# A change to a kernel

A Trainium2 kernel in raw Bass. Each change is traced through the code before it is run; then its result is given, and at the end why.

## The inputs

The reference program's inputs, by name, type and shape:

~~~text
L0_attn_a_x: float32 [4, 1024, 256]
L0_attn_a_norm_w: float32 [256]
L0_attn_a_in_proj_w: float32 [1024, 256]
L0_attn_a_conv_w: float32 [512, 1, 4]
L0_attn_a_conv_b: float32 [512]
L0_attn_a_x_proj_w: float32 [48, 512]
L0_attn_a_dt_proj_w: float32 [512, 16]
L0_attn_a_dt_proj_b: float32 [512]
L0_attn_a_A_log: float32 [512, 16]
L0_attn_a_D_param: float32 [512]
L0_attn_a_out_proj_w: float32 [256, 512]
L0_attn_b_wq: float32 [256, 256]
L0_attn_b_wk: float32 [256, 256]
L0_attn_b_wv: float32 [256, 256]
L0_attn_b_wo: float32 [256, 256]
L0_attn_b_Aq: float32 [256, 8]
L0_attn_b_Bq: float32 [8, 256]
L0_attn_b_Av: float32 [256, 8]
L0_attn_b_Bv: float32 [8, 256]
L0_ffn_fast_b: float32 [16, 16]
L0_ffn_w_fc: float32 [1024, 256]
L0_ffn_w_proj: float32 [256, 1024]
L0_ffn_u: float32 [1024, 16]
L0_ffn_v: float32 [16, 256]
L0_ffn_gate: float32 []
L1_attn_a_W_qkv: float32 [768, 256]
L1_attn_a_b_qkv: float32 [768]
L1_attn_b_ln1_w: float32 [256]
L1_attn_b_ln1_b: float32 [256]
L1_attn_b_q_w: float32 [256, 256]
L1_attn_b_q_b: float32 [256]
L1_attn_b_k_w: float32 [256, 256]
L1_attn_b_k_b: float32 [256]
L1_attn_b_v_w: float32 [256, 256]
L1_attn_b_v_b: float32 [256]
L1_attn_b_o_w: float32 [256, 256]
L1_attn_b_o_b: float32 [256]
L1_attn_b_ln2_w: float32 [256]
L1_attn_b_ln2_b: float32 [256]
L1_attn_b_fc_w: float32 [1024, 256]
L1_attn_b_fc_b: float32 [1024]
L1_attn_b_proj_w: float32 [256, 1024]
L1_attn_b_proj_b: float32 [256]
L1_ffn_gate_w: float32 [256, 8]
L1_ffn_gate_bias: float32 [8]
L1_ffn_w_gate: float32 [8, 256, 128]
L1_ffn_w_up: float32 [8, 256, 128]
L1_ffn_w_down: float32 [8, 128, 256]
L1_ffn_sw_gate: float32 [256, 256]
L1_ffn_sw_up: float32 [256, 256]
L1_ffn_sw_down: float32 [256, 256]
~~~

## The kernel

This version passes the check below. Parts that the changes do not touch are left out, as marked.

~~~python
from contextlib import ExitStack
import numpy as np
import concourse.bass as bass
from concourse import mybir
from concourse.alu_op_type import AluOpType as ALU
F32 = mybir.dt.float32
BF16 = mybir.dt.bfloat16
ACT = mybir.ActivationFunctionType
AX = mybir.AxisListType
P = 128
B, L, D = 4, 1024, 256
T = B * L
TILES = T // P
GT = 4
G = TILES // GT
GN = GT * P
KD = D // P
EPS = 1e-5
HID = 1024
HB = HID // P
class Ctx:
# ... lines 22 to 24 left out
        self.ident = self.keep("ident", [P, P])
        self.prepared = {}
        self.x_loaded = [nc.alloc_semaphore(f"x_loaded{i}") for i in range(3)]
    def keep(self, name, shape, dt=F32):
        return self.stack.enter_context(self.nc.sbuf_tensor(name, shape, dt))
# ... lines 30 to 33 left out
class Local:
# ... lines 35 to 45 left out
    def sb(self, name, shape, dt=F32):
        return self.stack.enter_context(self.nc.sbuf_tensor(f"{self.stage}_{name}", shape, dt))
    def ps(self, name, shape, dt=F32):
        return self.stack.enter_context(self.nc.psum_tensor(f"{self.stage}_{name}", shape, dt))
    def sem(self, name):
        self.sems.append(self.nc.alloc_semaphore(f"{self.stage}_{name}"))
        return self.sems[-1]
class Norm:
# ... lines 54 to 56 left out
        self.mv = s.sb("moments", [P, GT, 2])
        self.ve = s.sb("var_eps", [P, GT])
        self.rstd = s.sb("rstd", [P, GT])
        self.half = s.sb("minus_half", [P, GT])
# ... lines 61 to 73 left out
    def moments(self, dve, g):
        for j in range(GT):
            dve.bn_stats(self.st[:, j, :], self.c.x_tile(self.tile(g, j))).then_inc(self.stats_ready, 1)
        dve.wait_ge(self.stats_ready, g * GT + GT)
        dve.sem_inc(self.stats_seen, 1)
        for j in range(GT):
            dve.bn_aggr(self.mv[:, j, :], self.st[:, j, :]).then_inc(self.moments_ready, 1)
    def pool_prologue(self, pool):
        pool.memset(self.half[:, :], -0.5).then_inc(self.half_ready, 1)
        pool.memset(self.eps[:, :], EPS).then_inc(self.half_ready, 1)
        pool.wait_ge(self.half_ready, 2)
    def power(self, pool, g):
# ... lines 86 to 88 left out
        pool.tensor_tensor(self.rstd[:, :], self.ve[:, :], self.half[:, :], ALU.pow).then_inc(self.rstd_ready, 1)
    def normalise(self, dve, g, first=False):
        dve.wait_ge(self.rstd_ready, g + 1)
        if not first:
            dve.wait_ge(self.xn_used, g)
        for j in range(GT):
            dve.tensor_scalar(self.xn[:, j, :], self.c.x_tile(self.tile(g, j)), self.mv[:, j, 0:1],
                              self.rstd[:, j:j + 1], ALU.subtract, ALU.mult).then_inc(self.xn_ready, 1)
    def transposes(self, pe, g, first=False):
        pe.wait_ge(self.xn_ready, g * GT + GT)
        if not first:
            pe.wait_ge(self.xT_ready, g * KD)
        for k in range(KD):
            for j in range(GT):
                mm = pe.transpose(self.trp[:, k, j * P:(j + 1) * P], self.xn[:, j, k * P:(k + 1) * P],
                                  self.c.ident[:, :])
        mm.then_inc(self.xn_used, 1)
    def copy_out(self, act, g, gemms_done=None, count=None):
        act.wait_ge(self.xn_used, g + 1)
        if gemms_done is not None:
            act.wait_ge(gemms_done, count)
        for k in range(KD):
            act.copy(self.xT[:, k, :], self.trp[:, k, :]).then_inc(self.xT_ready, 1)
class TwiceNorm(Norm):
# ... lines 113 to 121 left out
    def power(self, pool, g):
# ... lines 123 to 130 left out
        pool.tensor_tensor(self.r2[:, :], self.v2e[:, :], self.half[:, :], ALU.pow).then_inc(self.r2_ready, 1)
    def normalise(self, dve, g, z_of, first=False):
        dve.wait_ge(self.rstd_ready, g + 1)
        for j in range(GT):
            dve.tensor_scalar(z_of(j), self.c.x_tile(self.tile(g, j)), self.mv[:, j, 0:1],
                              self.rstd[:, j:j + 1], ALU.subtract, ALU.mult).then_inc(self.z_ready, 1)
        dve.wait_ge(self.r2_ready, g + 1)
        if not first:
            dve.wait_ge(self.xn_used, g)
        for j in range(GT):
            dve.wait_ge(self.z_ready, g * GT + j + 1)
            dve.tensor_scalar(self.xn[:, j, :], z_of(j), self.r2[:, j:j + 1], None, ALU.mult).then_inc(self.xn_ready, 1)
# ... lines 143 to 152 left out
def stage_mamba(c):
    nc = c.nc
    bc = nc.dram_tensor("mamba_bc", (2 * NS, T), F32, kind="Internal").ap()
    with Local(c, "mamba") as s:
        banks = s.ps("banks", [P, 8, 512])
        norm = TwiceNorm(c, s, trp=banks[:, 6:8, :])
# ... lines 159 to 184 left out
        S = {n: s.sem(n) for n in names.split()}
        START = {"z_added": 2, "relu_ready": 1, "bc_stored": 16, "h_ready": AHEAD, "hc_ready": AHEAD, "hc_used": CB,
                 "skip_ready": CB, "yg_ready": CB, "out_used": 4, "out_filled": 2, "delta_ready": CB}
        def sem(n):
            return S[n]
# ... lines 190 to 195 left out
        with nc.Block() as block:
            @block.sync
            def _(sp):
# ... lines 199 to 207 left out
                def store(g):
                    sp.wait_ge(sem("xd_ready"), g + 1)
                    sp.dma_start(bc[:, bass.ds(g * GN, GN)], xd[DTR:XD, :]).then_inc(sem("bc_stored"), 16)
                def loads(g, after):
                    sp.wait_ge(sem("bc_stored"), g * 16 + 16 + START["bc_stored"])
                    for st in range(NS):
# ... lines 214 to 216 left out
                        sp.dma_start(bcs[:, st % 4, :, :], src.to_broadcast((P, 2, GN))).then_inc(sem(f"bc_loaded{st % 4}"), 16)
# ... lines 218 to 222 left out
            def _(pe):
                def front(g, n):
                    if n == 5:
                        pe.wait_ge(sem("relu_ready"), g * CB + 1)
# ... lines 227 to 266 left out
                def group(g, v, before, after):
                    for n in range(N):
                        sums(g, n)
                        if before and n in OUT_AT:
                            output(g - 1, 1 - v, OUT_AT.index(n))
                        if after:
                            front(g + 1, n)
                            front_end(g + 1, 1 - v, n)
# ... lines 275 to 286 left out
            def _(pool):
                norm.pool_prologue(pool)
                def inputs(g, v, n):
# ... lines 290 to 296 left out
                    pool.wait_ge(sem("h_ready"), g * N + n + 1 + AHEAD - CB)
                    pool.tensor_tensor(dBu[:, k, :], du[:, v, k, :], bcs[:, st % 4, 0, :], ALU.mult).then_inc(sem("dBu_ready"), 1)
                def group(g, v, before, after):
                    for n in range(N):
                        inputs(g, v, n)
                        if after and n == 4:
                            norm.power(pool, g + 1)
                        if after and n in (14, 18):
                            add_z(g + 1, (n - 14) // 4)
# ... lines 306 to 315 left out
            def _(act):
                def front(g, v, n, first=False):
                    if n == 9:
                        norm.copy_out(act, g, *(() if first else (sem("hp_filled"), g * 8)))
                    if n in COPY_AT:
# ... lines 321 to 323 left out
                        act.copy(xi[:, i, PAD:PAD + GN], banks[:, FB[i], :]).then_inc(sem("hp_used"), 1)
# ... lines 325 to 333 left out
                    if n == 44:
                        act.wait_ge(sem("xp_filled"), g + 1)
                        act.wait_ge(sem("bc_stored"), g * 16 + 16)
                        act.copy(xd[0:XD, :], banks[0:XD, 6, :]).then_inc(sem("xd_ready"), 1)
                    if 50 <= n < 54:
# ... lines 339 to 345 left out
                        act.activation(delta[:, v, k, :], banks[:, FB[(k + 1) % 4], :], ACT.Relu, bias=chan[:, k, 5:6])\
                           .then_inc(sem("relu_ready"), 1)
                    if n == 54:
                        for k in range(CB):
                            act.wait_ge(sem("abs_ready"), g * CB + k + 1)
                            act.activation(ex[:, k, :], ex[:, k, :], ACT.Exp, scale=-1.0).then_inc(sem("exp_ready"), 1)
# ... lines 352 to 355 left out
                def decay(g, v, n):
# ... lines 357 to 359 left out
                    act.wait_ge(sem("h_ready"), g * N + n + 1)
                    act.activation(dA[:, n % AHEAD, :], delta[:, v, k, :], ACT.Exp, scale=a_neg[:, k, st:st + 1])\
                       .then_inc(sem("dA_ready"), 1)
                def group(g, v, before, after):
                    for n in range(N):
                        decay(g, v, n)
                        if after:
                            front(g + 1, 1 - v, n)
# ... lines 368 to 372 left out
                group_loop(act, group)
            @block.vector
            def _(dve):
                STEPS = TAPS - 1
                def front(g, v, n, first=False):
                    if n == 0:
                        norm.moments(dve, g)
                    if n == 2:
# ... lines 381 to 384 left out
                        else:
                            dve.tensor_copy(xi[:, :, 0:PAD], xi[:, :, GN:GN + PAD]).then_inc(sem("carry_ready"), 1)
                    if n == 3:
                        dve.wait_ge(sem("z_added"), g * 2 + 2)
                        norm.normalise(dve, g, lambda j: zt[:, j, :], first=first)
                    for k, j in ((k, n - CONV_AT[k]) for k in range(CB) if CONV_AT[k] <= n < CONV_AT[k] + TAPS):
                        src = xi[:, k, j:j + GN]
# ... lines 392 to 397 left out
                        else:
                            dve.wait_ge(sem("conv_step"), (g * CB + k) * STEPS + j)
                            ins = dve.scalar_tensor_tensor(u[:, v, k, :], src, chan[:, k, j:j + 1], u[:, v, k, :],
# ... lines 401 to 406 left out
                def scan(g, v, n):
# ... lines 408 to 415 left out
                    dve.tensor_tensor_scan(h[:, n % AHEAD, :], dA[:, n % AHEAD, :], dBu[:, k, :],
                                           0.0 if v == 0 else h_end[:, st, k:k + 1], ALU.mult, ALU.add).then_inc(sem("h_ready"), 1)
                def times_c(g, n):
                    st, k = n // CB, n % CB
                    dve.wait_ge(sem("h_ready"), g * N + n + 1 + START["h_ready"])
                    dve.wait_ge(sem("hc_used"), g * N + n + 1)
                    dve.tensor_tensor(hc[:, k, :], h[:, n % AHEAD, :], bcs[:, st % 4, 1, :], ALU.mult).then_inc(sem("hc_ready"), 1)
                def keep_end(g, st):
                    dve.wait_ge(sem("h_ready"), g * N + st * CB + CB + START["h_ready"])
                    at = (st % 2) * CB
                    dve.tensor_copy(h_end[:, st, :], h[:, at:at + CB, GN - 1]).then_inc(sem("h_end_ready"), 1)
# ... lines 427 to 434 left out
                def add(g, i):
                    dve.wait_ge(sem("out_filled"), g * 2 + i + 1 + START["out_filled"])
                    at = c.x_pair(g * 2 + i)
                    dve.tensor_tensor(at, banks[:, 4 + i, :], at, ALU.add).then_inc(sem("out_used"), 1)
                def group(g, v, before, after):
# ... lines 440 to 456 left out
                for n in ("z_added", "relu_ready", "h_ready", "hc_ready", "hc_used", "skip_ready", "yg_ready", "out_used",
# ... lines 458 to 461 left out
                dve.wait_ge(sem("loaded"), 16 * 7)
                for k in range(KD):
                    dve.tensor_scalar(win[:, k, :], win[:, k, :], nw[:, k:k + 1], None, ALU.mult).then_inc(sem("w_ready"), 1)
                dve.wait_ge(sem("a_ready"), 1)
                dve.tensor_scalar(a_neg[:, :, :], a_log[:, :, :], -1.0, None, ALU.mult).then_inc(sem("a_ready"), 1)
                dve.wait_ge(c.x_loaded[0], 16)
                for n in range(N):
                    front(0, 0, n, first=True)
                dve.wait_ge(c.x_loaded[1], 16 * B)
                group_loop(dve, group)
                skip(G - 1, 1)
                for k in range(CB):
                    gate(G - 1, 1, k)
                for i in range(2):
                    add(G - 1, i)
RANK = 16
# ... lines 478 to 485 stand in the diff
        scale = s.sb("scale", [P, HB + KD])
        half = s.sb("half", [P, HB + KD])
        nhalf = s.sb("nhalf", [P, HB + KD])
        hi = s.sb("hi", [P, (HB + KD), HID])
        uT = s.sb("uT", [RANK, HID])
        fb = s.sb("fb", [RANK, RANK])
# ... lines 492 to 502 stand in the diff
            @block.sync
            def _(sp):
                sp.dma_start(wfc[:, :, :], c.ins["w_fc"].rearrange("(b p) d -> p b d", p=P)).then_inc(loaded, 16)
                sp.dma_start(wpr[:, :, :], c.ins["w_proj"].rearrange("(b p) d -> p b d", p=P)).then_inc(loaded, 16)
                sp.dma_start(uT[:, :], c.ins["uT"]).then_inc(small_loaded, 16)
                sp.dma_start(fb[:, :], c.ins["fast_b"]).then_inc(small_loaded, 16)
                sp.dma_start(v[:, :], c.ins["v"]).then_inc(small_loaded, 16)
                sp.dma_start(gate[:, :], c.ins["gate"].to_broadcast((RANK, 1))).then_inc(small_loaded, 16)
# ... lines 511 to 517 stand in the diff
                    done += last - first
                    dve.wait_ge(step, done)
                    at = slice(first, last)
                    dve.tensor_scalar(scale[:, at], scale[:, at], 1.0 / n, EPS, ALU.mult, ALU.max).then_inc(step, 1)
                    dve.wait_ge(step, done + 1)
                    dve.tensor_scalar(half[:, at], scale[:, at], 0.5, None, ALU.mult).then_inc(step, 1)
                    dve.tensor_scalar(nhalf[:, at], scale[:, at], -0.5, None, ALU.mult).then_inc(step, 1)
                    done += 3
# ... lines 526 to 544 stand in the diff
                for n in range(2):
                    mm = pe.matmul(pu[:, n, :], fb[:, :], uT[:, n * 512:(n + 1) * 512], start=True, stop=True)
                mm.then_inc(uf_ready, 1)
                pe.wait_ge(uf_scaled, 1)
                pe.wait_ge(tern_ready, HB)
                for k in range(KD):
                    for n in range(2):
                        for b in range(4):
                            pe.matmul(pw[:, 2 * k + n, b * P:(b + 1) * P], wfc[:, 4 * n + b, k * P:(k + 1) * P],
                                      c.ident[:, :], start=(b == 0), stop=False, skip_group_check=True)
                        mm = pe.matmul(pw[:, 2 * k + n, :], v[:, k * P:(k + 1) * P], ufT[:, n * 512:(n + 1) * 512],
                                       start=False, stop=True, skip_group_check=True)
                        mm.then_inc(tr_ready, 1)
                pe.wait_ge(tern_ready, HB + KD)
                for b in range(0, HB, 2):
                    pe.wait_ge(tr_used, b // 2 + 1)
                    for i in range(2):
                        for k in range(KD):
# ... lines 563 to 568 stand in the diff
                    act.wait_ge(tr_ready, i + 1)
                    act.copy(w1T[:, i // 2, (i % 2) * 512:(i % 2 + 1) * 512], pw[:, i, :]).then_inc(tr_used, 1)
# ... lines 571 to 619 stand in the diff
                norm.power(pool, 0)
                with pool.Fori(1, G) as g:
# ... lines 622 to 664 stand in the diff
KS = PARTS * AD
KM = KS + 2
Q_TILES = L // P
CHUNKS = 12
HG = 4
VP = 32
ST = 3
LORA_SCALE = 4.0
LORA_R = 8
def stage_attn(c):
    nc = c.nc
    with Local(c, "attn") as s:
        banks = s.ps("banks", [P, 8, 512])
        norm = Norm(c, s, trp=banks[:, 0:2, :])
        w = s.sb("w", [P, KD, 3 * D])
        wo = s.sb("wo", [P, KD, D])
# ... lines 681 to 702 left out
        oT = (s.sb("oT", [P, KD, GN]), rb[:, :, :, :].rearrange("p a h d -> p (a h d)").rearrange("p (k n) -> p k n", k=KD))
        names = ("loaded lora_filled w_ready qkv_filled qp_used roped r_ready p1_ready r1_ready p2_ready p3_ready dup_ready "
                 "stT_filled evac_act evac_dve sa_filled sa_used max_ready part_ready m_ready mt_filled mt_copied "
                 "m_loaded st_filled exp_ready pv_done vh_ready ov_ready ot_filled rec_ready o_used oT_filled oT_ready y_ready y_used consts zeroed parts_seen")
        S = {n: s.sem(n) for n in names.split()}
        def sem(n):
            return S[n]
        START = {"qp_used": 2, "p3_ready": 2, "r_ready": 2, "r1_ready": 2, "evac_act": 1, "evac_dve": 1, "sa_used": 2,
                 "exp_ready": ST + 2 * CHUNKS, "pv_done": ST + HG * CHUNKS, "vh_ready": 1, "ov_ready": 2, "ot_filled": 2,
                 "mt_copied": 1, "m_loaded": 16, "o_used": 1, "oT_ready": 1, "y_used": 1}
# ... lines 713 to 716 left out
        STEPS = [(kt, half, max(kt * P, half * 512), (half + 1) * 512 - max(kt * P, half * 512))
                 for kt in range(Q_TILES) for half in range(kt // GT, 2)]
        A_CHUNKS = [(qt, half, at, size) for qt in reversed(range(Q_TILES)) for half, (at, size) in enumerate(chunks(qt))]
        def head_loop(engine, body):
            body(0, 0, 0)
            with engine.Fori(0, HG - 1) as hh:
                for j in range(1, HG):
                    body(hh * HG + j, hh, j)
                body(hh * HG + HG, hh + 1, 0)
            for h in range(AH - HG + 1, AH):
                body(h, h // HG, h % HG)
        with nc.Block() as block:
            @block.sync
            def _(sp):
# ... lines 731 to 739 left out
                with sp.Fori(0, B) as b:
                    with sp.Fori(0, AH) as h:
# ... lines 742 to 744 left out
            def _(pe):
                def project(b, t):
                    at, j = 2 + 2 * (t % 2), t % GT
                    pe.wait_ge(sem("qp_used"), b * Q_TILES + t + 1)
                    for n, size, bank in ((0, 512, at), (512, 256, at + 1)):
                        for k in range(KD):
                            mm = pe.matmul(banks[:, bank, 0:size], norm.xT[:, k, j * P:(j + 1) * P], w[:, k, n:n + size],
# ... lines 752 to 767 left out
                def scores_q(b, h, i):
                    qt, half, at, size = A_CHUNKS[i]
                    pe.wait_ge(sem("sa_used"), (b * AH + h) * CHUNKS + i + 1)
                    diag = at + size == (qt + 1) * P
                    mm = pe.matmul(banks[:, i % 2, 0:size], qT[0:KS, bass.ds(h, 1), qt * P:(qt + 1) * P],
                                   kT[0:KS, bass.ds(h, 1), at:at + size], start=True, stop=not diag, skip_group_check=True)
                    if diag:
                        mm = pe.matmul(banks[:, i % 2, size - P:size], causal[:, 2, :], causal[:, 0, :],
                                       start=False, stop=True, skip_group_check=True)
                    mm.then_inc(sem("sa_filled"), 1)
                def scores_k(b, h, i):
                    H = b * AH + h
                    kt, _, at, size = STEPS[i]
# ... lines 781 to 783 left out
                    diag = at == kt * P
                    mm = pe.matmul(banks[:, 2 + i % ST, 0:size], kT[:, bass.ds(h, 1), kt * P:(kt + 1) * P],
                                   qT[:, bass.ds(h, 1), at:at + size], start=True, stop=not diag, skip_group_check=True)
                    if diag:
# ... lines 788 to 790 left out
                def values(b, h, hg, j, i, before=0):
                    kt, half, at, size = STEPS[i]
# ... lines 793 to 796 left out
                    if kt == 0 and j == 0:
                        pe.wait_ge(sem("ov_ready"), b * (2 * AH // HG) + hg * 2 + half + 1)
                    pe.matmul(banks[j * VP:(j + 1) * VP, 6 + half, at - half * 512:at - half * 512 + size], vh[:, j, kt, :],
                              probs[:, i % ST, 0:size], start=(kt == 0), stop=(at == kt * P and (kt + 1) % GT == 0),
# ... lines 801 to 807 left out
                def turn(b, hg, u, copied):
# ... lines 809 to 812 left out
                    for n in range(GT):
                        mm = pe.transpose(banks[:, 5, n * P:(n + 1) * P], ov[:, (u * GT + n) * P:(u * GT + n + 1) * P],
                                          c.ident[:, :])
                    mm.then_inc(sem("ot_filled"), 1)
                def body(b, h, hg, j):
# ... lines 818 to 842 left out
                with pe.Fori(0, B) as b:
# ... lines 844 to 846 left out
                    pe.wait_ge(sem("y_used"), b * 2 + 1)
# ... lines 848 to 882 left out
                    for u in range(2):
# ... lines 884 to 888 left out
                        mm.then_inc(sem("y_ready"), 1)
# ... lines 890 to 926 left out
            def _(act):
                def evac(b, t, i):
# ... lines 929 to 931 left out
                    act.copy(dst, bf[6 + i % 2][0:rows, :, :]).then_inc(sem("evac_act"), 1)
                def first_part(b, t):
# ... lines 934 to 937 left out
                    act.copy(stk[:, t % 4, :, 0:AD], r[:, t % 2]).then_inc(sem("p1_ready"), 1)
                def second_part(b, t):
                    act.wait_ge(sem("r1_ready"), b * Q_TILES + t + 3)
                    act.copy(stk[:, t % 4, :, 4 * AD:5 * AD], r1[:, t % 2]).then_inc(sem("p2_ready"), 1)
                def exps(b, h, i):
                    H = b * AH + h
                    size = STEPS[i][3]
# ... lines 945 to 948 left out
                def copy_max(b, h):
# ... lines 950 to 952 left out
                    act.copy(nmT[:, :], bf[5][0:2 * Q_TILES, 0, :]).then_inc(sem("mt_copied"), 1)
                def copy_sums(b, hg, u):
# ... lines 955 to 957 left out
                    act.copy(ov[:, u * 512:(u + 1) * 512], banks[:, 6 + u, :]).then_inc(sem("ov_ready"), 1)
                def body(b, h, hg, j):
                    peeled = isinstance(h, int)
                    for i in range(CHUNKS):
                        exps(b, h, i)
                        if i == 1 and j == 0 and not (peeled and h == 0):
                            copy_sums(b, hg - 1, 1)
                        if i == 4 and not (peeled and h == AH - 1):
                            copy_max(b, h + 1)
                        if i == 9 and j == HG - 1:
                            copy_sums(b, hg, 0)
# ... lines 969 to 971 left out
                act.copy(causal[:, :, :], causal32[:, :, :]).then_inc(sem("consts"), 1)
                with act.Fori(0, B) as b:
                    for t in range(LAST):
                        if t < Q_TILES:
                            if t == 0:
                                norm.copy_out(act, b * 2)
                            if t == GT - 1:
                                norm.copy_out(act, b * 2 + 1, sem("qkv_filled"), b * Q_TILES + GT)
# ... lines 980 to 991 left out
                    for u in range(2):
                        act.wait_ge(sem("oT_filled"), b * 2 + u + 1)
                        for k in range(KD):
                            act.copy(oT[u][:, k, :], banks[:, 6 * u + k, :]).then_inc(sem("oT_ready"), 1)
            @block.vector
            def _(dve):
                def rotate(b, t):
# ... lines 999 to 1007 left out
                    for e in range(2):
                        last = dve.tensor_tensor(rb2[:, :, :, e], qk2[:, :, :, 1 - e],
                                                 sn[:, :, e].unsqueeze(1).to_broadcast((P, 2 * AH, AD // 2)), ALU.mult)
                    last.then_inc(sem("roped"), 1)
# ... lines 1012 to 1015 left out
                def remainder(b, t):
                    dve.wait_ge(sem("p1_ready"), b * Q_TILES + t + 1)
                    dve.wait_ge(sem("p3_ready"), b * Q_TILES + t + 1)
                    dve.tensor_tensor(r1[:, t % 2], r[:, t % 2], stk[:, t % 4, :, 0:AD], ALU.subtract).then_inc(sem("r1_ready"), 1)
# ... lines 1020 to 1031 left out
                def chunk_max(b, h, slot, i):
                    qt, half, _, size = A_CHUNKS[i]
# ... lines 1034 to 1036 left out
                def head_max(b, h, slot):
# ... lines 1038 to 1043 left out
                    dve.tensor_tensor(nmb[:, slot, 1, :], nm[:, slot, :], nmb[:, slot, 0, :], ALU.subtract).then_inc(sem("m_ready"), 1)
                def normalise(b, hg, u):
                    R = b * (2 * AH // HG) + hg * 2 + u
                    dve.wait_ge(sem("ot_filled"), R + 1 + START["ot_filled"])
                    oo = banks[:, 5, :].rearrange("p (q j d) -> p q j d", j=HG, d=VP)
                    dve.reciprocal(rec[:, u, :, :], oo[:, :, :, AD]).then_inc(sem("rec_ready"), 1)
                    dve.wait_ge(sem("rec_ready"), R + 1)
                    for n in range(GT):
                        last = dve.tensor_tensor(o[:, u * GT + n, bass.ds(hg * (HG * AD), HG * AD)].rearrange("p (j d) -> p j d", d=AD),
                                                 oo[:, n, :, 0:AD],
                                                 rec[:, u, n, :].unsqueeze(2).to_broadcast((P, HG, AD)), ALU.mult)
                    last.then_inc(sem("o_used"), 1)
                def body(b, h, hg, j):
                    peeled = isinstance(h, int)
                    for i in range(CHUNKS):
                        if not (peeled and h >= AH - 2):
                            chunk_max(b, h + 2, j % 2, i)
                        if j == 0 and not (peeled and h == 0) and i in (6, 10):
                            normalise(b, hg - 1, (i - 6) // 4)
                    if not (peeled and h >= AH - 2):
                        head_max(b, h + 2, j % 2)
# ... lines 1065 to 1077 left out
                def sequence(b, last=False):
# ... lines 1079 to 1098 left out
                    for u in range(2):
                        dve.wait_ge(sem("y_ready"), b * 2 + u + 1)
                        at = c.x[:, bass.ds((b * 2 + u) * GT * D, GT * D)]
                        dve.tensor_tensor(at, banks[:, 2 + 2 * u:4 + 2 * u, :].rearrange("p a n -> p (a n)"), at, ALU.add)\
                           .then_inc(sem("y_used"), 1)
# ... lines 1104 to 1108 left out
NH, HDIM = 16, 16
SEQ = B
LIN_SCALE = HDIM ** -0.5 * SEQ ** -0.5
def stage_lin(c):
    nc = c.nc
    with Local(c, "lin") as s:
        norm = Norm(c, s, tile=lambda g, j: j * G + g)
# ... lines 1116 to 1122 left out
        yp = s.ps("yp", [P, SEQ, D])
        loaded, qkv_filled, qkv_copied, biased = s.sem("loaded"), s.sem("qkv_filled"), s.sem("qkv_copied"), s.sem("biased")
        suffix_ready, qk_ready, score_ready = s.sem("suffix_ready"), s.sem("qk_ready"), s.sem("score_ready")
        pv_ready, y_ready, y_used = s.sem("pv_ready"), s.sem("y_ready"), s.sem("y_used")
# ... lines 1127 to 1136 left out
        with nc.Block() as block:
# ... lines 1138 to 1143 left out
            def _(pe):
# ... lines 1145 to 1153 left out
                def sums(g, first=False):
                    for q in range(SEQ):
                        pe.wait_ge(pv_ready, g * SEQ + q + 1 + PV)
                        if q % 2 == 0 and not first:
                            pe.wait_ge(y_used, g * 2 - 1 + q // 2)
# ... lines 1159 to 1161 left out
                        if q % 2 == 1:
                            mm.then_inc(y_ready, 1)
# ... lines 1164 to 1166 left out
                def group(g, slot, before, after, after2):
                    if after:
                        norm.transposes(pe, g + 1)
                        project(g + 1)
                    sums(g, first=not before)
                walk(pe, group)
            @block.gpsimd
            def _(pool):
# ... lines 1175 to 1186 left out
                def group(g, slot, before, after, after2):
                    if after2:
                        norm.power(pool, g + 2)
                    if after:
                        bias_and_suffix(g + 1, 1 - slot)
# ... lines 1192 to 1197 left out
            def _(act):
                def group(g, slot, before, after, after2):
                    if before:
                        norm.copy_out(act, g, qkv_filled, g * SEQ)
                    else:
                        norm.copy_out(act, g)
                    act.wait_ge(pv_ready, g * SEQ + SEQ)
                    for j in range(SEQ):
                        act.wait_ge(qkv_filled, g * SEQ + j + 1)
                        act.copy(qkv[:, slot, j, :, :].rearrange("p a n -> p (a n)"), qp[:, j % 2, 0:3 * D]).then_inc(qkv_copied, 1)
# ... lines 1208 to 1210 left out
            def _(dve):
# ... lines 1212 to 1224 left out
                def products(g, slot, first=False):
                    dve.wait_ge(score_ready, g * SEQ + SEQ)
                    if not first:
                        dve.wait_ge(y_ready, g * 2)
                    for q in range(SEQ):
                        for t in range(SEQ):
                            last = dve.tensor_tensor(pv[:, q, t * D:(t + 1) * D].rearrange("p (h d) -> p h d", d=HDIM),
# ... lines 1232 to 1234 left out
                        last.then_inc(pv_ready, 1)
                def add(g):
                    for i in range(2):
                        dve.wait_ge(y_ready, g * 2 + i + 1)
                        at = x4[:, 2 * i:2 * i + 2, bass.ds(g * D, D)]
                        dve.scalar_tensor_tensor(at, yp[:, 2 * i:2 * i + 2, :], LIN_SCALE, at, ALU.mult,
                                                 ALU.add).then_inc(y_used, 1)
                def group(g, slot, before, after, after2):
                    if after2:
                        norm.moments(dve, g + 2)
                    scores(g, slot, first=not before)
                    if after2:
                        norm.normalise(dve, g + 2)
                    products(g, slot, first=not before)
                    if before:
                        add(g - 1)
# ... lines 1251 to 1258 left out
EG = 4
SB_ = 2
MB = E + SB_
ROUTED_SCALE = 2.5
# ... lines 1263 to 1279 left out
def stage_moe(c, name, out=None):
    nc = c.nc
    wg, wu, wd, wr, bias, below, w_loaded = (c.prepared["moe"][n] for n in ("wg", "wu", "wd", "wr", "bias", "below", "loaded"))
    with Local(c, name) as s:
        norm = Norm(c, s)
# ... lines 1285 to 1287 left out
        pair = s.sb("pair", [P, GT, EG])
# ... lines 1289 to 1297 left out
        hp = s.ps("hp", [P, 4, GN])
        yp = s.ps("yp", [P, GT, D])
# ... lines 1300 to 1303 left out
        h_ready, y_ready, y_used = s.sem("h_ready"), s.sem("y_ready"), s.sem("y_used")
        STEPS = 18
        stored = s.sem("stored")
        with nc.Block() as block:
            if out is not None:
                @block.sync
                def _(sp):
                    def store(g, b, v):
                        sp.wait_ge(y_used, g * 2 + 2)
# ... lines 1313 to 1326 left out
            def _(pe):
                def transposes(g, first=False):
                    if not first:
                        pe.wait_ge(h_ready, g * MB - SB_)
                    norm.transposes(pe, g, first)
# ... lines 1332 to 1340 left out
                def broadcast(g, e):
                    if e == 0:
                        pe.wait_ge(w_ready, g + 1)
                    if e >= 2:
                        pe.wait_ge(h_ready, g * MB + e - 1)
# ... lines 1346 to 1362 left out
                def down(g, first=False):
                    pe.wait_ge(h_ready, g * MB + MB)
                    for j in range(GT):
                        if j % 2 == 0 and not first:
                            pe.wait_ge(y_used, g * 2 - 1 + j // 2)
                        for b in range(MB):
                            mm = pe.matmul(yp[:, j, :], h[:, b, j * P:(j + 1) * P], wd[:, b, :],
                                           start=(b == 0), stop=(b == MB - 1))
                        if j % 2 == 1:
                            mm.then_inc(y_ready, 1)
# ... lines 1373 to 1387 left out
            def _(act):
                def group(g, first=False):
# ... lines 1390 to 1407 left out
            def _(dve):
                def ranks(g, n, values, at):
# ... lines 1410 to 1417 left out
                    for j in range(GT):
                        last = dve.tensor_tensor(b_[:, j], b_[:, j], tri[:, j], ALU.mult)
# ... lines 1420 to 1425 left out
                def gate(g):
                    def step(ins, n):
# ... lines 1428 to 1444 left out
                    for j in range(GT):
                        last = dve.tensor_scalar(w[:, j, :], tmp[:, j, :], wsum[:, j:j + 1], ROUTED_SCALE, ALU.mult, ALU.mult)
                    last.then_inc(w_ready, 1)
                def blocks(g, first=False, last=False):
                    for b in range(MB):
# ... lines 1450 to 1454 left out
                        up = hp[:, 2 * (b % 2) + 1, :]
# ... lines 1456 to 1466 left out
                def add(g):
                    for i in range(2):
                        dve.wait_ge(y_ready, g * 2 + i + 1)
                        at = c.x_pair(g * 2 + i)
                        dve.tensor_tensor(at, yp[:, 2 * i:2 * i + 2, :].rearrange("p a n -> p (a n)"), at,
                                          ALU.add).then_inc(y_used, 1)
# ... lines 1473 to 1487 left out
MH, MD = 16, 16
# ... lines 1489 to 1496 left out
        norm = TwiceNorm(c, s)
# ... lines 1498 to 1615 left out
def mix_heads(c, scr, scr_o, stored_o, qz, cleared, fw):
    nc = c.nc
    with Local(c, "mixB") as s:
# ... lines 1619 to 1642 left out
        with nc.Block() as block:
            @block.sync
            def _(sp):
# ... lines 1646 to 1656 left out
                def diagonal(block_):
                    step = P + MD
# ... lines 1659 to 1677 left out
            def _(pe):
# ... lines 1679 to 1685 left out
                def half(n, slot, first=False):
# ... lines 1687 to 1725 left out
            def _(act):
                def half(n, slot, first=False):
# ... lines 1728 to 1742 left out
            def _(dve):
                def normalise(n, slot, i, early):
                    dve.wait_ge(pv_done, n * QH + (i + 1) * (QH // 2))
                    if i == 0 and not early:
                        dve.wait_ge(stored_o, (n - 1) * 16)
                    o = op[:, i, 0:OB * (MD + 1)].rearrange("p (a d) -> p a d", d=MD + 1)
                    dve.reciprocal(rec[:, slot, i * OB:(i + 1) * OB], o[:, :, MD]).then_inc(rec_ready, 1)
                    dve.wait_ge(rec_ready, n * 2 + i + 1)
                    dve.tensor_tensor(oh[:, slot, i * OB:(i + 1) * OB, :], o[:, :, 0:MD],
                                      rec[:, slot, i * OB:(i + 1) * OB].unsqueeze(2).to_broadcast((P, OB, MD)),
                                      ALU.mult).then_inc(o_ready, 1)
                def half(n, slot, first=False, early=False):
# ... lines 1755 to 1765 left out
                for slot in range(2):
                    last = dve.memset(ve[:, slot, :, MD:MD + 1], 1.0)
# ... lines 1768 to 1773 left out
def mix_finish(c, z, scr_o, fw):
    nc = c.nc
    with Local(c, "mixC") as s:
        norm = Norm(c, s)
# ... lines 1778 to 1783 left out
        hp = s.ps("hp", [P, 4, GN])
        yp = s.ps("yp", [P, GT, D])
# ... lines 1786 to 1788 left out
        h_filled, h_ready, y_ready, y_used = s.sem("h_filled"), s.sem("h_ready"), s.sem("y_ready"), s.sem("y_used")
# ... lines 1790 to 1792 left out
        with nc.Block() as block:
# ... lines 1794 to 1809 left out
            def _(pe):
# ... lines 1811 to 1830 left out
                def group(g, first=False, last=False):
# ... lines 1832 to 1873 left out
            def _(act):
# ... lines 1875 to 1880 left out
                def group(g, first=False, last=False):
                    if first:
                        norm.copy_out(act, g)
                    else:
                        norm.copy_out(act, g, h_filled, g * HB)
                    for b in range(HB):
                        if b == 2 and not last:
                            turned(g + 1)
                        act.wait_ge(h_filled, g * HB + b + 1)
                        if b == 0 and not first:
                            act.wait_ge(y_ready, g * 2)
                        act.activation(h[:, b, :], hp[:, b % 4, :], ACT.Gelu, bias=fcb[:, b:b + 1]).then_inc(h_ready, 1)
# ... lines 1893 to 1925 left out
                def add(g):
                    dve.wait_ge(za_step, g * ZA + 4)
                    xg = c.x[:, bass.ds(g * GT * D, GT * D)]
                    xg3 = xg.rearrange("p (j d) -> p j d", d=D)
                    dve.tensor_tensor(xg3, xg3, pb[:, :].unsqueeze(1).to_broadcast((P, GT, D)), ALU.add).then_inc(xb_ready, 1)
                    dve.wait_ge(xb_ready, g + 1)
                    for i in range(2):
                        dve.wait_ge(y_ready, g * 2 + i + 1)
                        at = c.x_pair(g * 2 + i)
                        dve.tensor_tensor(at, flat(yp[:, 2 * i:2 * i + 2, :]), at, ALU.add).then_inc(y_used, 1)
# ... lines 1936 to 2041 left out
def kernel(**inputs):
# ... lines 2043 to 2046 left out
    for name, a in {**host_layouts(inputs), **host_constants()}.items():
        a = np.ascontiguousarray(a)
        arrays[f"in_{name}_dram"] = a
        ins[name] = nc.dram_tensor(f"in_{name}_dram", a.shape, mybir.dt.from_np(a.dtype), kind="ExternalInput").ap()
# ... lines 2051 to 2054 left out
~~~

## The check

Each version is built for the chip and then run in the instruction-level simulator with its race detector on. The run must end, and the outputs must be finite and agree with the reference within bounds. A version can fail by a data race, a semaphore race, a deadlock, NaN or inf, wrong values, a read of memory that it has not written, or a refusal by the build. The simulator fills memory that was never written with NaN and refuses most reads of bytes that still belong to an earlier tile. The race detector takes semaphore waits and drains, with what follows from them, as order. Queue order serves between TensorE's matmuls and transposes, except in the row-tile case below; on another engine it does not order a compute instruction's write after an earlier compute instruction's read, whatever the distance. It also counts as data races, when nothing orders them, two engines on one PSUM bank and 32-partition quadrant, reads included; two matmuls from different row tiles of one tiling mode into one bank and quadrant; and two Pool instructions in which different Q7 cores both read or both write the same 16 partitions, the cores being counted from each operand's start partition. A wait on an engine's compute instruction covers its earlier compute instructions. Most reads of SBUF or PSUM bytes last written under another tensor's name are refused, padding included.

## Change 1, to the kernel above

~~~diff
--- before.py
+++ after.py
@@ -478,8 +478,9 @@
 def prepare_ffn(c):
     nc = c.nc
     w1T = c.keep("ffn_w1T", [P, KD, HID])
-    w2T = c.keep("ffn_w2T", [P, HB, D])
-    c.prepared["ffn"] = (w1T, w2T)
+    w2T = c.keep("ffn_w2T", [P, HB, D], BF16)
+    w2s = c.keep("ffn_w2s", [P, 2, D])
+    c.prepared["ffn"] = (w1T, w2T, w2s)
     with Local(c, "ffnprep") as s:
         wfc = s.sb("wfc", [P, HB, D])
         wpr = s.sb("wpr", [P, KD, HID])
@@ -492,11 +493,15 @@
         v = s.sb("v", [RANK, D])
         gate = s.sb("gate", [RANK, 1])
         ufT = s.sb("ufT", [RANK, HID])
+        ones = s.sb("ones", [P, P])
+        diag = s.sb("diag", [P, KD, P])
+        psc = s.ps("psc", [P, D])
         pu = s.ps("pu", [RANK, 2, 512])
         pw = s.ps("pw", [P, 4, 512])
         loaded, small_loaded = s.sem("loaded"), s.sem("small_loaded")
         step, uf_ready, uf_scaled = s.sem("step"), s.sem("uf_ready"), s.sem("uf_scaled")
         tern_ready, tr_ready, tr_used = s.sem("tern_ready"), s.sem("tr_ready"), s.sem("tr_used")
+        diag_ready, scale_filled = s.sem("diag_ready"), s.sem("scale_filled")
         rows = [(wfc[:, b, :], hi[:, b, 0:D], D) for b in range(HB)] + \
                [(wpr[:, b, :], hi[:, HB + b, :], HID) for b in range(KD)]
         with nc.Block() as block:
@@ -511,7 +516,7 @@
             @block.vector
             def _(dve):
                 done = 0
-                def matrix(first, last, n):
+                def matrix(first, last, n, scaled):
                     nonlocal done
                     for i in range(first, last):
                         dve.tensor_reduce(scale[:, i:i + 1], rows[i][0], AX.X, ALU.add, apply_absolute_value=True).then_inc(step, 1)
@@ -526,19 +531,24 @@
                     dve.wait_ge(step, done)
                     for i in range(first, last):
                         w, up, _ = rows[i]
-                        dve.tensor_scalar(up, w, half[:, i:i + 1], scale[:, i:i + 1], ALU.is_gt, ALU.mult).then_inc(step, 1)
+                        size, times = (scale[:, i:i + 1], (ALU.mult,)) if scaled else (None, ())
+                        dve.tensor_scalar(up, w, half[:, i:i + 1], size, ALU.is_gt, *times).then_inc(step, 1)
                         dve.wait_ge(step, done + 1)
-                        dve.tensor_scalar(w, w, nhalf[:, i:i + 1], scale[:, i:i + 1], ALU.is_lt, ALU.mult).then_inc(step, 1)
+                        dve.tensor_scalar(w, w, nhalf[:, i:i + 1], size, ALU.is_lt, *times).then_inc(step, 1)
                         dve.wait_ge(step, done + 2)
                         done += 2
                         dve.tensor_tensor(w, up, w, ALU.subtract).then_inc(tern_ready, 1)
+                dve.memset(ones[:, :], 1.0).then_inc(diag_ready, 1)
                 dve.wait_ge(loaded, 32)
-                matrix(0, HB, D)
+                matrix(0, HB, D, True)
                 dve.wait_ge(uf_ready, 1)
                 dve.wait_ge(small_loaded, 64)
                 dve.tensor_scalar(ufT[:, :], pu[:, :, :].rearrange("p a n -> p (a n)"), gate[:, 0:1], None,
                                   ALU.mult).then_inc(uf_scaled, 1)
-                matrix(HB, HB + KD, HID)
+                matrix(HB, HB + KD, HID, False)
+                for k in range(KD):
+                    dve.tensor_scalar(diag[:, k, :], c.ident[:, :], scale[:, HB + k:HB + k + 1], None, ALU.mult)\
+                       .then_inc(diag_ready, 1)
             @block.tensor
             def _(pe):
                 pe.wait_ge(small_loaded, 64)
@@ -563,6 +573,10 @@
                             mm = pe.transpose(pw[:, b // 2, i * D + k * P:i * D + (k + 1) * P],
                                               wpr[:, k, (b + i) * P:(b + i + 1) * P], c.ident[:, :])
                     mm.then_inc(tr_ready, 1)
+                pe.wait_ge(diag_ready, 1 + KD)
+                for k in range(KD):
+                    mm = pe.matmul(psc[:, k * P:(k + 1) * P], ones[:, :], diag[:, k, :], start=True, stop=True)
+                mm.then_inc(scale_filled, 1)
             @block.scalar
             def _(act):
                 for i in range(4):
@@ -571,49 +585,68 @@
                 for i in range(4):
                     act.wait_ge(tr_ready, 5 + i)
                     act.copy(w2T[:, 2 * i:2 * i + 2, :].rearrange("p a n -> p (a n)"), pw[:, i, :]).then_inc(tr_used, 1)
+                act.wait_ge(scale_filled, 1)
+                for i in range(2):
+                    act.copy(w2s[:, i, :], psc[:, :]).then_inc(tr_used, 1)
+SP_ = 3
+HR = 4
 def stage_ffn(c, name):
     nc = c.nc
-    w1T, w2T = c.prepared["ffn"]
+    w1T, w2T, w2s = c.prepared["ffn"]
     with Local(c, name) as s:
         norm = Norm(c, s)
-        r = s.sb("relu", [P, 2, GN])
-        h = s.sb("h", [P, HB, GN])
+        r = s.sb("relu", [P, HR, GN])
+        h = s.sb("h", [P, HR, GN])
+        rest = s.sb("rest", [P, HR, GN])
+        hs = s.sb("hs", [P, 2, HB, SP_, GN], BF16)
+        ys = s.sb("ys", [P, 2, 2 * D])
         hp = s.ps("hp", [P, 4, GN])
         yp = s.ps("yp", [P, GT, D])
-        h_filled, relu_ready, h_ready = s.sem("h_filled"), s.sem("relu_ready"), s.sem("h_ready")
-        y_ready, y_used = s.sem("y_ready"), s.sem("y_used")
+        h_filled, relu_ready, h_ready, hi_ready = s.sem("h_filled"), s.sem("relu_ready"), s.sem("h_ready"), s.sem("hi_ready")
+        rest_ready, mid_ready, lo_ready = s.sem("rest_ready"), s.sem("mid_ready"), s.sem("lo_ready")
+        y_ready, ys_ready, y_used = s.sem("y_ready"), s.sem("ys_ready"), s.sem("y_used")
+        def pairs(engine, body):
+            body(0, 0)
+            with engine.Fori(0, G // 2 - 1) as m:
+                body(m * 2 + 1, 1)
+                body(m * 2 + 2, 0)
+            body(G - 1, 1)
         with nc.Block() as block:
             @block.tensor
             def _(pe):
-                def up(g, first=False):
+                def up(g):
                     pe.wait_ge(norm.xT_ready, g * KD + KD)
                     for b in range(HB):
-                        if not (first and b < 4):
+                        if not (isinstance(g, int) and g == 0 and b < 4):
                             pe.wait_ge(h_ready, g * HB + b - 3)
                         for k in range(KD):
                             mm = pe.matmul(hp[:, b % 4, :], w1T[:, k, b * P:(b + 1) * P], norm.xT[:, k, :],
                                            start=(k == 0), stop=(k == KD - 1))
                         mm.then_inc(h_filled, 1)
-                def down(g, first=False):
-                    pe.wait_ge(h_ready, g * HB + HB)
+                def down(g, v):
+                    pe.wait_ge(lo_ready, g * HB + HB)
                     for j in range(GT):
-                        if j % 2 == 0 and not first:
-                            pe.wait_ge(y_used, g * 2 - 1 + j // 2)
+                        if j % 2 == 0 and not (isinstance(g, int) and g == 0):
+                            pe.wait_ge(ys_ready, g * 2 - 1 + j // 2)
                         for b in range(HB):
-                            mm = pe.matmul(yp[:, j, :], h[:, b, j * P:(j + 1) * P], w2T[:, b, :],
-                                           start=(b == 0), stop=(b == HB - 1))
+                            for a in range(SP_):
+                                mm = pe.matmul(yp[:, j, :], hs[:, v, b, a, j * P:(j + 1) * P], w2T[:, b, :],
+                                               start=(b == 0 and a == 0), stop=(b == HB - 1 and a == SP_ - 1))
                         if j % 2 == 1:
                             mm.then_inc(y_ready, 1)
                 norm.transposes(pe, 0, first=True)
-                up(0, first=True)
+                up(0)
                 norm.transposes(pe, 1)
-                down(0, first=True)
                 up(1)
-                with pe.Fori(2, G) as g:
-                    norm.transposes(pe, g)
-                    down(g - 1)
-                    up(g)
-                down(G - 1)
+                down(0, 0)
+                with pe.Fori(1, G // 2) as m:
+                    norm.transposes(pe, m * 2)
+                    up(m * 2)
+                    down(m * 2 - 1, 1)
+                    norm.transposes(pe, m * 2 + 1)
+                    up(m * 2 + 1)
+                    down(m * 2, 0)
+                down(G - 1, 1)
             @block.gpsimd
             def _(pool):
                 norm.pool_prologue(pool)
@@ -622,43 +655,84 @@
                     norm.power(pool, g)
             @block.scalar
             def _(act):
-                def relu(g, first=False):
-                    for b in range(HB):
-                        act.wait_ge(h_filled, g * HB + b + 1)
-                        if not (first and b < 2):
-                            act.wait_ge(h_ready, g * HB + b - 1)
-                        act.activation(r[:, b % 2, :], hp[:, b % 4, :], ACT.Relu).then_inc(relu_ready, 1)
+                def split(g, v):
+                    for b in range(HB + 2):
+                        if b < HB:
+                            act.wait_ge(h_filled, g * HB + b + 1)
+                            if not (isinstance(g, int) and g == 0 and b < HR):
+                                act.wait_ge(h_ready, g * HB + b - HR + 1)
+                            act.activation(r[:, b % HR, :], hp[:, b % 4, :], ACT.Relu).then_inc(relu_ready, 1)
+                        if 1 <= b < HB + 1:
+                            act.wait_ge(h_ready, g * HB + b)
+                            if b == 1 and not (isinstance(g, int) and g < 2):
+                                act.wait_ge(y_ready, g * 2 - 2)
+                            act.copy(hs[:, v, b - 1, 0, :], h[:, (b - 1) % HR, :]).then_inc(hi_ready, 1)
+                        if b >= 2:
+                            act.wait_ge(rest_ready, g * HB + b - 1)
+                            act.copy(hs[:, v, b - 2, 1, :], rest[:, (b - 2) % HR, :]).then_inc(mid_ready, 1)
                 norm.copy_out(act, 0)
-                relu(0, first=True)
-                with act.Fori(1, G) as g:
-                    norm.copy_out(act, g, h_filled, g * HB)
-                    relu(g)
+                def group(g, v):
+                    if not (isinstance(g, int) and g == G - 1):
+                        norm.copy_out(act, g + 1, h_filled, g * HB + HB)
+                    split(g, v)
+                pairs(act, group)
             @block.vector
             def _(dve):
-                def square(g, first=False):
-                    for b in range(HB):
-                        dve.wait_ge(relu_ready, g * HB + b + 1)
-                        if b == 0 and not first:
-                            dve.wait_ge(y_ready, g * 2)
-                        dve.tensor_tensor(h[:, b, :], r[:, b % 2, :], r[:, b % 2, :], ALU.mult).then_inc(h_ready, 1)
+                def split(g, v):
+                    for b in range(HB + 2):
+                        if b < HB:
+                            dve.wait_ge(relu_ready, g * HB + b + 1)
+                            if not (isinstance(g, int) and g == 0 and b < HR):
+                                dve.wait_ge(hi_ready, g * HB + b - HR + 1)
+                                dve.wait_ge(rest_ready, g * HB + b - HR + 1)
+                            dve.tensor_tensor(h[:, b % HR, :], hp[:, b % 4, :], r[:, b % HR, :], ALU.mult).then_inc(h_ready, 1)
+                        if 1 <= b < HB + 1:
+                            dve.wait_ge(hi_ready, g * HB + b)
+                            if not (isinstance(g, int) and g == 0 and b <= HR):
+                                dve.wait_ge(lo_ready, g * HB + b - HR)
+                            dve.tensor_tensor(rest[:, (b - 1) % HR, :], h[:, (b - 1) % HR, :], hs[:, v, b - 1, 0, :],
+                                              ALU.subtract).then_inc(rest_ready, 1)
+                        if b >= 2:
+                            dve.wait_ge(mid_ready, g * HB + b - 1)
+                            if b == 2 and not (isinstance(g, int) and g < 2):
+                                dve.wait_ge(y_ready, g * 2 - 2)
+                            dve.tensor_tensor(hs[:, v, b - 2, 2, :], rest[:, (b - 2) % HR, :], hs[:, v, b - 2, 1, :],
+                                              ALU.subtract).then_inc(lo_ready, 1)
                 def add(g):
                     for i in range(2):
                         dve.wait_ge(y_ready, g * 2 + i + 1)
+                        if not (isinstance(g, int) and g == 0):
+                            dve.wait_ge(y_used, g * 2 + i - 1)
+                        dve.tensor_tensor(ys[:, i, :], yp[:, 2 * i:2 * i + 2, :].rearrange("p a n -> p (a n)"),
+                                          w2s[:, :, :].rearrange("p a n -> p (a n)"), ALU.mult).then_inc(ys_ready, 1)
+                    for i in range(2):
+                        dve.wait_ge(ys_ready, g * 2 + i + 1)
                         pair = c.x_pair(g * 2 + i)
-                        dve.tensor_tensor(pair, yp[:, 2 * i:2 * i + 2, :].rearrange("p a n -> p (a n)"), pair,
-                                          ALU.add).then_inc(y_used, 1)
+                        dve.tensor_tensor(pair, ys[:, i, :], pair, ALU.add).then_inc(y_used, 1)
                 norm.moments(dve, 0)
                 norm.normalise(dve, 0, first=True)
                 norm.moments(dve, 1)
                 norm.normalise(dve, 1)
-                square(0, first=True)
-                with dve.Fori(1, G - 1) as g:
-                    norm.moments(dve, g + 1)
-                    add(g - 1)
-                    norm.normalise(dve, g + 1)
-                    square(g)
+                split(0, 0)
+                norm.moments(dve, 2)
+                norm.normalise(dve, 2)
+                split(1, 1)
+                add(0)
+                with dve.Fori(1, G // 2 - 1) as m:
+                    norm.moments(dve, m * 2 + 1)
+                    norm.normalise(dve, m * 2 + 1)
+                    split(m * 2, 0)
+                    add(m * 2 - 1)
+                    norm.moments(dve, m * 2 + 2)
+                    norm.normalise(dve, m * 2 + 2)
+                    split(m * 2 + 1, 1)
+                    add(m * 2)
+                norm.moments(dve, G - 1)
+                norm.normalise(dve, G - 1)
+                split(G - 2, 0)
+                add(G - 3)
+                split(G - 1, 1)
                 add(G - 2)
-                square(G - 1)
                 add(G - 1)
 AH, AD = 16, 16
 PARTS = 6
~~~

### Trace

1. The diff, hunk by hunk.
- `prepare_ffn` head: `w2T` becomes BF16, and a kept tensor `w2s` [P, 2, D] F32 joins the tuple.
- Prep tensors: `ones`, `diag` in SBUF, `psc` [P, D] in PSUM, semaphores `diag_ready`, `scale_filled`.
- `matrix` gains `scaled`; w_proj keeps bare -1/0/1 values and DVE builds `diag`.
- PE adds two matmuls into `psc`; ACT adds two copies into `w2s`.
- `stage_ffn` buffers: `r` and `h` of 4 slots, `rest` of 4, `hs` [P, 2, 8, 3, 512] BF16, `ys` [P, 2, 512]; new semaphores, and the helper `pairs`.
- PE: `up` keeps the 4-slot `hp` ring, `down` sums 24 matmuls per tile, and the group order changes.
- ACT: `relu` becomes `split`, and `group` puts `copy_out(g + 1)` ahead of `split(g)`.
- DVE: `square` becomes a three-part `split`, `add` goes through `ys`, and the group order changes.

2. Prep arithmetic. With `scaled` False the call is `dve.tensor_scalar(up, w, half, None, ALU.is_gt)`, one comparison per row. Then `up - w` gives 1, 0 or -1, exact in BF16. `diag[:, k, :]` is ident times the per-partition scale of row block HB + k. Since `ones.T @ diag` sums over partitions, column n of block k is scale[n, HB + k] on every partition. That is the scale of output channel k*128 + n. The values close.

3. Prep ordering. `diag_ready` gets 1 from the memset of `ones` and 2 from the diag writes. PE waits for `1 + KD` = 3, so both operands are complete. `diag` reads `scale` columns that `matrix` has already waited for through `step`. `scale_filled` rides on the second matmul, and the Trainium skill's tensor engine page says matmuls complete in program order, so ACT reads both halves finished. The second `start=True` clears the bank's bits, but nothing accumulates onto the first half afterwards, so its data stay. `tr_used` rises to 10, and PE's waits on it reach only 4.

4. Does `psc` disturb the banks? It takes 1 KiB and is declared before `pu`. Whether the next tensor then starts on a bank boundary depends on the allocator, and no printed line shows it. By size, one bank for `psc`, two for `pu` and four for `pw` make 7 of 8. Nothing is concluded from the placement.

5. Space in `stage_ffn`, per partition: r 8 KiB, h 8, rest 8, hs 2*8*3*512*2 = 49,152 bytes, ys 4 KiB. That is 76 KiB against 20 before. `c.x` holds 32 KiB, `w1T` 8, `w2T` 4 and `w2s` 2. Some of `Norm`'s tensors are left out, so the total cannot be formed, and nothing printed brings it near 208 KiB.

6. PE group order with G = 8: up(0), up(1), down(0,0). For m = 1: up(2), down(1,1), up(3), down(2,0). For m = 3: up(6), down(5,1), up(7), down(6,0). Then down(7,1). Slots v = g % 2 match those that `pairs` gives ACT (0:0, 1:1, 2:0, up to 7:1) and those of DVE.

7. Run `up(0)` on PE. It waits for `norm.xT_ready` >= 2. ACT's leading `norm.copy_out(act, 0)` supplies this after `xn_used` 1, from the transposes of group 0. For b = 0, 1, 2, 3 no wait applies, and `h_filled` rises to 4. At b = 4 the condition is false, so `pe.wait_ge(h_ready, g * HB + b - 3)` asks for `h_ready` >= 1.

8. Who raises `h_ready` to 1? Only DVE's `split`: `dve.tensor_tensor(h[:, b % HR, :], hp[:, b % 4, :], r[:, b % HR, :], ALU.mult).then_inc(h_ready, 1)`. It follows `dve.wait_ge(relu_ready, g * HB + b + 1)`, which at g = 0, b = 0 asks for `relu_ready` >= 1. The only increment of `relu_ready` is ACT's Relu inside `split(0, 0)`.

9. Does ACT reach `split(0, 0)`? After the leading copy it calls `pairs(act, group)`, whose first call is `body(0, 0)`. Group 0 is not G - 1, so `norm.copy_out(act, g + 1, h_filled, g * HB + HB)` comes first. Inside, `act.wait_ge(self.xn_used, g + 1)` asks for 2, then `act.wait_ge(gemms_done, count)` asks for `h_filled` >= 8. Only then does `split(g, v)` begin.

10. Could `h_filled` reach 8 another way? Its increments are one per b in `up`. PE stopped with 4, and b = 4 through 7 lie behind the wait on `h_ready`. `xn_used` at 2 is unreachable too: transposes(1) stands after `up(0)` in PE's stream. So ACT stops at the `xn_used` wait, even before the `h_filled` one.

11. The cycle in values: ACT waits for `xn_used` >= 2 (`xn_used` is 1). PE, which would raise it after `up(0)`, waits for `h_ready` >= 1. DVE, which would raise that, waits for `relu_ready` >= 1. ACT would raise that after its wait. The old code ran `relu(g)` right after `copy_out(g)`, before `copy_out(g + 1)`, which broke this chain.

12. Could DVE rescue it? DVE does moments and normalise of groups 0 and 1. Normalising 1 waits for `rstd_ready` 2 and `xn_used` 1, both reachable. Then it enters `split(0, 0)` and stops at b = 0. It touches none of the missing semaphores before that.

13. The remaining places, briefly. The `h` slot at b = 4 waits for `hi_ready` and `rest_ready` >= 1, so both readers are done. `rest` waits for `lo_ready` before reuse. `hs` at g = 2 waits for `y_ready` >= 2, the two increments of down(0). ACT's Relu and DVE's product both read `hp[:, b % 4, :]` but are ordered by `relu_ready`. PE refills that bank only after `h_ready`, which follows both reads. Both `down` operands are BF16 and accumulate in fp32 PSUM. `down` at g = 1, j = 0 waits for `ys_ready` >= 1, the read of yp pair 0. None of these adds an earlier fault.

14. Weighing. The wait cycle of steps 7 to 12 holds on every schedule, at the first group of the first ffn stage. The placement of `psc` and the space total of step 5 are left open, and no printed line decides them. The forecast is a hang: PE, ACT and DVE stop for ever in group 0.

Verdict before the run: it deadlocks (chance of passing: 3 in 100).

### Result

The version deadlocked.

~~~text
DeadlockException: Deadlock detected!
simulate(): machine quiescent with 47 timeline(s) still parked — deadlock:
  core 0 I-6831: parked on SemWait { wait: SyncWait { sync_type: semaphore, id: 114, ant_name: Some("ffn1_h_ready"), wait_mode: sem_ge_imm, wait_value: Some(1), wait_reg: None }, receive_overhead_ns: 29 }
  core 0 I-7433: parked on SemWait { wait: SyncWait { sync_type: semaphore, id: 105, ant_name: Some("ffn1_moments_ready"), wait_mode: sem_ge_reg, wait_value: None, wait_reg: Some("Pool_tmp_7430") }, receive_overhead_ns: 35 }
  core 0 I-7446: parked on SemWait { wait: SyncWait { sync_type: semaphore, id: 110, ant_name: Some("ffn1_xn_used"), wait_mode: sem_ge_imm, wait_value: Some(2), wait_reg: None }, receive_overhead_ns: 4 }
[cut]
~~~

## Trying a fix

Steps 7 to 11 found this. The cut message's first line, `ffn1_h_ready` at 1, is PE's wait; its last, `ffn1_xn_used` at 2, is ACT's. The fix has ACT run `split(g, v)` before `copy_out(g + 1)`, so only those lines swap.

~~~diff
--- before.py
+++ after.py
@@ -673,7 +673,7 @@
                 norm.copy_out(act, 0)
                 def group(g, v):
+                    split(g, v)
                     if not (isinstance(g, int) and g == G - 1):
                         norm.copy_out(act, g + 1, h_filled, g * HB + HB)
-                    split(g, v)
                 pairs(act, group)
             @block.vector
~~~

Relu of group 0 now needs only `h_filled`, so DVE raises `h_ready` and PE finishes `up(0)` and `transposes(1)`. `copy_out(1)` then finds `xn_used` 2 and `h_filled` 8. Later groups close likewise: `down(g - 1, ...)` needs only `lo_ready` and `ys_ready` from earlier work. No count or space changes. The remaining risk is a race or a wrong value that the deadlock hid, in the mixed BF16 splits or a left-out line. Chance of passing: 85 in 100.

The patched version passed the check.

The pass confirms that the swap cures the cycle, though it was not run on a chip. No left-out line was guessed at. The forecast's "needs only `h_filled`" is false from b = 2 on: that Relu stands in ACT's queue behind the first high copy, which waits for `h_ready`. From b = 4 on, `act.wait_ge(h_ready, g * HB + b - HR + 1)` applies too. With the swap, `copy_out(g + 1)` follows the last middle copies, which wait on DVE.

## Why change 1 failed

The rule comes from the code: each queue stops at an unmet wait, so no increment that a wait needs to reach its count may stand, directly or through other queues, behind that same wait. Increments beyond that count may. The Trainium skill's page on debugging hangs lists unsatisfiable semaphore waits as a cause of hangs, so a chip would hang too (not run). The passing kernel ran `relu(g)` before the copy-out of g + 1.

The trace in hindsight. The forecast of a deadlock was right, and steps 7 to 11 decided it. Step 14 names PE, ACT and DVE; the message adds a Pool wait, likely a consequence of the same cycle. Step 4 left the placement of `psc` open and step 5 the space total; the build accepted both. The deadlocked run did not exercise the counts for later groups in step 13. The patched version ran them all and passed, so no earlier or later fault was hidden there.

To carry over. When a change moves a wait ahead of other work in one queue, follow each increment that the wait needs back through the waits in front of it, and see that none of them needs the work now behind the moved wait. Ring depths count in this: here `up` fills four `hp` banks and needs `h_ready` for the other four of its eight blocks.
